# Input stage: the start of the first block reordered, with the adapter set-up moved inside it, split input loads, and part of the weight low halves moved to Pool

A Trainium2 kernel in raw Bass, reviewed for correctness before it was run.

## The reference

~~~python
import numpy as np
import jax
import jax.numpy as jnp
def _softmax(x, axis=-1):
    return jax.nn.softmax(x, axis=axis)
def _gelu(x):
    return jax.nn.gelu(x, approximate=True)
def _silu(x):
    return jax.nn.silu(x)
def _sigmoid(x):
    return jax.nn.sigmoid(x)
def _layernorm(x, axis=-1, eps=1e-05):
    m = jnp.mean(x, axis=axis, keepdims=True)
    v = jnp.var(x, axis=axis, keepdims=True)
    return (x - m) / jnp.sqrt(v + eps)
def _scatter_add(tgt, idx, src, axis=0):
    return tgt.at[idx].add(src)
def _segment_sum(src, seg, n):
    return jax.ops.segment_sum(src, seg, n)
kernel_name = 'mk_sandwich_d1_jaxref_r8_28b76e'
def setup_inputs(seed: int=0):
    np.random.seed(seed)
    _w = jnp.asarray
    def _L0_attn_setup():
        import jax, jax.numpy as jnp
        import numpy as np
        N_HEAD = 32
        ROPE_BASE = 10000.0
        def _rope_cos_sin(T, n_elem, dtype):
            theta = 1.0 / ROPE_BASE ** (jnp.arange(0, n_elem, 2, dtype=dtype) / n_elem)
            seq_idx = jnp.arange(T, dtype=dtype)
            idx_theta = jnp.outer(seq_idx, theta)
            idx_theta2 = jnp.concatenate([idx_theta, idx_theta], axis=-1)
            return (jnp.cos(idx_theta2), jnp.sin(idx_theta2))
        def _apply_rope(x, cos, sin):
            d2 = x.shape[-1] // 2
            rot = jnp.concatenate([-x[..., d2:], x[..., :d2]], axis=-1)
            return x * cos + rot * sin
        key = jax.random.key(seed)
        k1, k2, k3, k4 = jax.random.split(key, 4)
        B, T, C = (1, 256, 512)
        s_in = 1.0 / np.sqrt(C)
        return {'x': jax.random.normal(k1, (B, T, C), jnp.float32), 'w_attn': jax.random.normal(k2, (3 * C, C), jnp.float32) * s_in, 'w_proj': jax.random.normal(k3, (C, C), jnp.float32) * s_in, 'adapter_wte': jax.random.normal(k4, (10, C), jnp.float32), 'gating': jnp.ones((1,), jnp.float32)}
    _L0_attn_in = _L0_attn_setup()
    def _L0_ffn_setup():
        import jax, jax.numpy as jnp
        import numpy as np
        D = 512
        F = 1376
        B, S = (4, 256)
        key = jax.random.key(seed)
        k_x, k_g, k_u, k_d = jax.random.split(key, 4)
        scale = 0.02
        return {'x': jax.random.normal(k_x, (B, S, D), dtype=jnp.float32), 'W_gate': jax.random.normal(k_g, (F, D), dtype=jnp.float32) * scale, 'W_up': jax.random.normal(k_u, (F, D), dtype=jnp.float32) * scale, 'W_down': jax.random.normal(k_d, (D, F), dtype=jnp.float32) * scale}
    _L0_ffn_in = _L0_ffn_setup()
    _d = {'L0_attn_x': _L0_attn_in['x'], 'L0_attn_w_attn': _L0_attn_in['w_attn'], 'L0_attn_w_proj': _L0_attn_in['w_proj'], 'L0_attn_adapter_wte': _L0_attn_in['adapter_wte'], 'L0_attn_gating': _L0_attn_in['gating'], 'L0_ffn_W_gate': _L0_ffn_in['W_gate'], 'L0_ffn_W_up': _L0_ffn_in['W_up'], 'L0_ffn_W_down': _L0_ffn_in['W_down']}
    _x0 = _d['L0_attn_x']
    _d['L0_attn_x'] = jax.random.normal(jax.random.fold_in(jax.random.key(seed), 1), (2, 1024, 512), dtype=_x0.dtype)
    del _x0
    return _d
def reference(L0_attn_x, L0_attn_w_attn, L0_attn_w_proj, L0_attn_adapter_wte, L0_attn_gating, L0_ffn_W_gate, L0_ffn_W_up, L0_ffn_W_down):
    def _L0_attn_ref(x, w_attn, w_proj, adapter_wte, gating):
        import jax, jax.numpy as jnp
        import numpy as np
        N_HEAD = 32
        ROPE_BASE = 10000.0
        def _rope_cos_sin(T, n_elem, dtype):
            theta = 1.0 / ROPE_BASE ** (jnp.arange(0, n_elem, 2, dtype=dtype) / n_elem)
            seq_idx = jnp.arange(T, dtype=dtype)
            idx_theta = jnp.outer(seq_idx, theta)
            idx_theta2 = jnp.concatenate([idx_theta, idx_theta], axis=-1)
            return (jnp.cos(idx_theta2), jnp.sin(idx_theta2))
        def _apply_rope(x, cos, sin):
            d2 = x.shape[-1] // 2
            rot = jnp.concatenate([-x[..., d2:], x[..., :d2]], axis=-1)
            return x * cos + rot * sin
        B, T, C = x.shape
        H = N_HEAD
        hd = C // H
        qkv = jnp.einsum('btc,oc->bto', x, w_attn)
        q, k, v = jnp.split(qkv, 3, axis=-1)
        q = q.reshape(B, T, H, hd).transpose(0, 2, 1, 3)
        k = k.reshape(B, T, H, hd).transpose(0, 2, 1, 3)
        v = v.reshape(B, T, H, hd).transpose(0, 2, 1, 3)
        cos, sin = _rope_cos_sin(T, hd, x.dtype)
        q = _apply_rope(q, cos, sin)
        k = _apply_rope(k, cos, sin)
        scores = jnp.einsum('bhqd,bhkd->bhqk', q, k) / jnp.sqrt(jnp.asarray(hd, x.dtype))
        causal = jnp.tril(jnp.ones((T, T), bool))
        scores = jnp.where(causal, scores, jnp.asarray(-jnp.inf, x.dtype))
        attn = jax.nn.softmax(scores, axis=-1)
        y = jnp.einsum('bhqk,bhkd->bhqd', attn, v)
        aT = adapter_wte.shape[0]
        prefix = adapter_wte[None]
        aqkv = jnp.einsum('btc,oc->bto', prefix, w_attn)
        _, ak, av = jnp.split(aqkv, 3, axis=-1)
        ak = ak.reshape(1, aT, H, hd).transpose(0, 2, 1, 3)
        av = av.reshape(1, aT, H, hd).transpose(0, 2, 1, 3)
        ascores = jnp.einsum('bhqd,xhkd->bhqk', q, ak) / jnp.sqrt(jnp.asarray(C, x.dtype))
        ascores = gating[0] * jax.nn.softmax(ascores.astype(jnp.float32), axis=-1).astype(q.dtype)
        y = y + jnp.einsum('bhqk,xhkd->bhqd', ascores, av)
        y = y.transpose(0, 2, 1, 3).reshape(B, T, C)
        return jnp.einsum('btc,oc->bto', y, w_proj)
    def _L0_ffn_ref(x, W_gate, W_up, W_down):
        import jax, jax.numpy as jnp
        import numpy as np
        D = 512
        F = 1376
        B, S = (4, 256)
        out_shape = x.shape[:-1] + (W_down.shape[0],)
        xt = x.reshape(-1, x.shape[-1])
        up = xt @ W_up.T
        gate = jax.nn.silu(xt @ W_gate.T)
        y = gate * up @ W_down.T
        return y.reshape(out_shape)
    x = L0_attn_x
    x = x + _layernorm(_L0_attn_ref(_layernorm(x, axis=-1), L0_attn_w_attn, L0_attn_w_proj, L0_attn_adapter_wte, L0_attn_gating), axis=-1)
    x = x + _layernorm(_L0_ffn_ref(_layernorm(x, axis=-1), L0_ffn_W_gate, L0_ffn_W_up, L0_ffn_W_down), axis=-1)
    return x
_drawn_inputs = setup_inputs
def setup_inputs(seed=0):
    import zlib
    import numpy as np
    out = dict(_drawn_inputs(seed))
    spreads = {}
    factors = {}
    for name, (base, spread) in spreads.items():
        noise = np.random.default_rng([zlib.crc32(name.encode()), seed]).standard_normal(out[name].shape)
        drawn = base * np.exp(spread * noise) if base else spread * noise
        out[name] = jnp.asarray(drawn.astype(out[name].dtype))
    for name, factor in factors.items():
        out[name] = (out[name] * factor).astype(out[name].dtype)
    return out
~~~

## The kernel before

This version passed the check below.

Parts that the change does not touch are left out, as marked.

~~~python
import concourse.bass as bass
from concourse import mybir
from concourse.alu_op_type import AluOpType as ALU
from contextlib import ExitStack
F32 = mybir.dt.float32
F32R = mybir.dt.float32r
BF16 = mybir.dt.bfloat16
ACT = mybir.ActivationFunctionType
AX = mybir.AxisListType
P = 128
B, T, C = 2, 1024, 512
H, D = 32, 16
HALF = D // 2
F = 1376
AT = 10
BLK = 512
NB = B * T // BLK
HB = T // BLK
TT = BLK // P
NT = B * T // P
CC = C // P
HG = 4
NHG = H // HG
NG = B * NHG
KT = T // P
KQ = 3 * D
KR = 96
VW = D + 1
HT = P // HALF
A8 = 8 * AT
NF = -(-F // P)
FW = [min(P, F - f * P) for f in range(NF)]
W_UP, W_DOWN = CC * F, 2 * CC * F
W_ALL = 2 * CC * F + NF * C
PT = 2
W = PT * P
NP = NT // PT
NPB = NP // B
EARLY_WEIGHTS = 8
EPS = 1e-5
MASKED = -3.0e38
NBUF = 4
NPROB = 6
NS = 3
TURN = 3
LEAD = 11
LAG = 4
PATTERN = "SMPPSMPPSMSMSMSSMSSMSMPPSMMSSMMSPPMSMSMSMSMPPSMMSPPMSMSMSS"
def names(ctx, nc, text):
    out = []
    for word in text.split():
        name, _, k = word.partition("*")
        if k:
            out.append([ctx.enter_context(nc.semaphore(f"{name}{i}")) for i in range(int(k))])
        else:
            out.append(ctx.enter_context(nc.semaphore(name)))
    return out
def wait_alone(engine, passed, sem, value):
    engine.wait_ge(sem, value)
    engine.sem_inc(passed, 1)
def split_matmuls(nc, out, pairs):
    last = None
    for k, (lh, ll, rh, rl) in enumerate(pairs):
# ... lines 64 to 66 left out
    return last
def over(ap, times, axis):
    shape = list(ap.shape)
    shape.insert(axis, times)
    return ap.unsqueeze(axis).to_broadcast(shape)
class Map:
    def __init__(self, nc, at):
        self.nc, self.at, self.start = nc, -(-at // 32) * 32, {}
    def put(self, name, shape, dt=F32):
# ... lines 76 to 102 left out
    for s in range(2):
        r = 64 * s
        engine.dma_start(k_op[buf][r:r + 2 * D].bitcast(F32), k[n, s]).then_inc(op_in[buf], 16)
        engine.dma_start(k_op[buf][r + 2 * D:r + 3 * D].bitcast(F32), k[n, s, 0:D]).then_inc(op_in[buf], 16)
        for c in range(HB):
            engine.dma_start(q_op[buf][r + D:r + 3 * D, c].bitcast(F32), q[n, s, c]).then_inc(op_in[buf], 16)
            engine.dma_start(q_op[buf][r:r + D, c].bitcast(F32), q[n, s, c, 0:D]).then_inc(op_in[buf], 16)
    engine.dma_start(vg[buf][:], d["v_groups"][n]).then_inc(op_in[buf], 16)
def stage_inputs(nc, block, ctx, semctx, passed, d, ident, minus_half, low, place, masks_of, operands, op_sems):
    (x_in, tables_in, wqk_in, wv_in, small_in, w_high, w_low, a8_ready, prep, masks, ad_keys, ad_copied, ad_ps, ad_ready,
     stat_step, x_stats, x_rstd, xn_ready, xT_ps, xT_high, xT_low, qk_ps, roped, rot, high, low_made, parts_out,
     v_ps, v_ready, v_stored, as_ps, as_step, as_sub, as_exp, as_gain, as_prob,
     aT_ps, aT_ready, ya_ps, ya_ready, ya_stored) = names(semctx, nc, """
        x_in*2 tables_in wqk_in wv_in small_in w_high w_low a8_ready prep masks ad_keys ad_copied ad_ps ad_ready
        stat_step x_stats x_rstd xn_ready xT_ps xT_high xT_low qk_ps*2 roped*2 rot*2 high*2 low*2 parts_out*2
        v_ps v_ready*2 v_stored*2 as_ps as_step as_sub as_exp as_gain as_prob
        aT_ps aT_ready ya_ps ya_ready*2 ya_stored*2""")
    ident_h, causal_h = masks_of
    q_op, k_op, vg = operands
    op_const, op_in, mask_const, mask_in = op_sems
    left = {}
    work = low.put("work", [P, 4096])
    wqk_raw = work[:].rearrange("p (c n) -> p c n", c=CC)
    rope_t = work[:].rearrange("p (s k n) -> p s k n", s=2, k=4)
    wv_at = low.at
    part_h, part_l = low.put("part_h", [P, 2, 2, BLK], F32R), low.put("part_l", [P, 2, 2, BLK], F32R)
    wv_raw = nc.alloc_sbuf_tensor_at("wv_raw", [P, CC, C], F32, offset=wv_at)
# ... lines 130 to 155 left out
    a_max = sb("a_max", [P, H])
    a_p = sb("a_p", [P, 2, H, AT])
    a_sum, a_rcp, a_gain = sb("a_sum", [P, H]), sb("a_rcp", [P, H]), sb("a_gain", [P, 2, H])
    a_prob = sb("a_prob", [P, 2, H * AT])
    a_pT = sb("a_pT", [A8, 2, 4, P])
    ya_out = sb("ya_out", [P, 2, C])
    ps_qk = ctx.enter_context(nc.psum_tensor("ps_qk", [P, 4, BLK], F32))
    ps_t = ctx.enter_context(nc.psum_tensor("ps_t", [P, 2, BLK], F32))
    ps_v = ctx.enter_context(nc.psum_tensor("ps_v", [P, C], F32))
    ps_a = ctx.enter_context(nc.psum_tensor("ps_a", [P, BLK], F32))
    @block.sync
    def _(sp):
        sp.dma_start(x[:, 0], d["x"][0]).then_inc(x_in[0], 16)
        for c in range(CC):
            sp.dma_start(wqk_raw[:, c], d["wqk"][:, c]).then_inc(wqk_in, 16)
        sp.dma_start(a_raw[:], d["adapter"]).then_inc(small_in, 16)
        sp.dma_start(gate[:], d["gating"]).then_inc(small_in, 16)
        sp.dma_start(wv_raw[:], d["wv"]).then_inc(wv_in, 16)
        for to, src in (cos[:], d["cos"]), (sin[:], d["sin"]):
            sp.dma_start(to, src).then_inc(tables_in, 16)
        sp.dma_start(x[:, 1], d["x"][1]).then_inc(x_in[1], 16)
        sp.wait_ge(mask_const, 6)
        for half in (ident_h, causal_h):
            sp.dma_start(half[64:P], half[0:64]).then_inc(mask_in, 16)
        for b in range(B):
            for half in range(HB):
                n = b * HB + half
                if n + 2 < NB:
                    sp.wait_ge(xn_ready, n + 1)
                    sp.dma_start(x[:, n % 2], d["x"][n + 2]).then_inc(x_in[n % 2], 16)
                for pair in range(4):
                    s, g = pair % 2, pair % 2
# ... lines 188 to 209 left out
    def _(pool):
        pool.memset(head_of[:], 1.0).then_inc(prep, 1)
        pool.memset(head_row[:], 1.0).then_inc(prep, 1)
        pool.wait_ge(prep, 2)
        pool.affine_select(out=head_of[:], in_=head_of[:], compare_op=ALU.is_ge, fill=0.0, base=0,
                           pattern=[[-HALF, HT], [0, AT]], channel_multiplier=1).then_inc(prep, 1)
        pool.affine_select(out=head_row[:], in_=head_row[:], compare_op=ALU.is_ge, fill=0.0, base=0,
                           pattern=[[-AT, 8], [0, D]], channel_multiplier=1).then_inc(prep, 1)
        pool.wait_ge(prep, 4)
        pool.affine_select(out=head_of[:], in_=head_of[:], compare_op=ALU.is_ge, fill=0.0, base=HALF - 1,
                           pattern=[[HALF, HT], [0, AT]], channel_multiplier=-1).then_inc(masks, 1)
        pool.affine_select(out=head_row[:], in_=head_row[:], compare_op=ALU.is_ge, fill=0.0, base=AT - 1,
                           pattern=[[AT, 8], [0, D]], channel_multiplier=-1).then_inc(masks, 1)
        pool.memset(v_out[:], 1.0).then_inc(masks, 1)
        def rstd_of(n):
            pool.wait_ge(x_stats, n + 1)
            pool.wait_ge(xn_ready, n)
            pool.tensor_tensor(rstd[:], veps[:], minus_half[:], op=ALU.pow).then_inc(x_rstd, 1)
        rstd_of(0)
        build_masks(pool, passed, ident_h, causal_h, mask_const)
        ones_below(pool, passed, k_op[0], op_const[0])
        for b in range(B):
            for half in range(HB):
                n = b * HB + half
                if n == NB - 1:
                    pool.wait_ge(xn_ready, NB)
                    wait_alone(pool, passed, low_made[1], 2 * n)
                    ones_below(pool, passed, k_op[1], op_const[1])
                for pair in range(4):
# ... lines 239 to 243 left out
                    if pair < 2:
                        pool.wait_ge(as_ps, TT * n)
                    pool.tensor_tensor(r[:, 0], rope_t[:, s, 0], rope_t[:, s, 1], op=ALU.subtract)
                    pool.tensor_tensor(r[:, 1], rope_t[:, s, 2], rope_t[:, s, 3], op=ALU.add)\
                        .then_inc(rot[s], 1)
                    if pair == 0 and n + 1 < NB:
                        rstd_of(n + 1)
                    pool.wait_ge(high[s], use + 1)
                    pool.wait_ge(rot[s], use + 1)
                    pool.tensor_tensor(part_l[:, s], r, part_h[:, s].bitcast(F32), op=ALU.subtract)\
                        .then_inc(low_made[s], 1)
    @block.scalar
    def _(act):
        for c in range(CC):
            act.wait_ge(wqk_in, 16 * CC)
            act.activation(wqk_h[:, c], wqk_raw[:, c], ACT.Copy).then_inc(w_high, 1)
        act.wait_ge(small_in, 32)
        act.activation(a_h[:], a_raw[:], ACT.Copy).then_inc(w_high, 1)
        act.wait_ge(wv_in, 16)
        act.activation(wv_h[:], wv_raw[:], ACT.Copy).then_inc(w_high, 1)
        act.wait_ge(w_high, CC + 1)
        act.activation(a8_h[:], over(a_h[:], 8, 2), ACT.Copy).then_inc(a8_ready, 1)
        act.wait_ge(w_low, CC + 1)
        act.activation(a8_l[:], over(a_l[:], 8, 2), ACT.Copy).then_inc(a8_ready, 1)
        act.wait_ge(ad_keys, 1)
        act.activation(ad_k[:], ps_a[0:AT, :], ACT.Copy).then_inc(ad_copied, 1)
        for b in range(B):
            for half in range(HB):
                n = b * HB + half
                for c in range(CC):
                    act.wait_ge(xT_ps, n * CC + c + 1)
                    act.activation(xT_h[:, c], ps_t[:, c % 2], ACT.Copy).then_inc(xT_high, 1)
                if b == 1:
                    act.wait_ge(op_const[half], 2)
                    for s in range(2):
                        act.wait_ge(parts_out[s], 16 * 4 * 2 * HB)
                        act.wait_ge(v_stored[s], 16 * 2 * HB)
                    load_group(act, d, operands, op_in, half)
                def high_of(pair):
                    s, use = pair % 2, n * 2 + pair // 2
                    act.wait_ge(rot[s], use + 1)
                    act.wait_ge(parts_out[s], 64 * use)
                    act.wait_ge(low_made[s], use)
                    act.activation(part_h[:, s], qr[:, 2 * pair:2 * pair + 2] if pair < 2 else kr[:, s],
                                   ACT.Copy).then_inc(high[s], 1)
                def v_of(tt):
                    s, use = tt % 2, n * 2 + tt // 2
                    act.wait_ge(v_ps, n * TT + tt + 1)
                    act.wait_ge(v_stored[s], 16 * use)
                    if tt == 0:
                        act.wait_ge(masks, 3)
                    act.activation(v_out[:, s, :, 0:D], ps_v[:].rearrange("p (h w) -> p h w", h=H),
                                   ACT.Copy).then_inc(v_ready[s], 1)
                def exp_of(tt):
                    act.wait_ge(as_sub, n * TT + tt + 1)
                    act.activation(a_p[:, tt % 2], a_p[:, tt % 2], ACT.Exp, scale=C ** -0.5)\
                        .then_inc(as_exp, 1)
                def pT_of(tt):
                    act.wait_ge(aT_ps, n * TT + tt + 1)
                    act.activation(a_pT[:, tt % 2], ps_t[0:A8, 0].rearrange("p (g t) -> p g t", g=4),
                                   ACT.Copy).then_inc(aT_ready, 1)
                def ya_of(tt):
                    s, use = tt % 2, n * 2 + tt // 2
                    act.wait_ge(ya_ps, n * TT + tt + 1)
                    act.wait_ge(ya_stored[s], 16 * use)
                    act.activation(ya_out[:, s], ps_t[:, 1], ACT.Copy).then_inc(ya_ready[s], 1)
                for step in (high_of, 0), (high_of, 1), (exp_of, 0), (high_of, 2), (pT_of, 0), (exp_of, 1), \
                        (v_of, 0), (high_of, 3), (exp_of, 2), (ya_of, 0), (pT_of, 1), (v_of, 1), (exp_of, 3), \
                        (ya_of, 1), (pT_of, 2), (v_of, 2), (ya_of, 2), (pT_of, 3), (v_of, 3), (ya_of, 3):
                    step[0](step[1])
    @block.vector
    def _(dve):
        def stats_of(n, at):
            dve.wait_ge(x_in[at], 16 * (n // 2 + 1))
            for tt in range(TT):
                nc.vector.bn_stats(stats[:, tt], x[:, at, tt]).then_inc(stat_step, 1)
            dve.wait_ge(xn_ready, n)
            wait_alone(dve, passed, stat_step, 2 * TT * n + TT)
            for tt in range(TT):
                nc.vector.bn_aggr(meanvar[:, tt], stats[:, tt]).then_inc(stat_step, 1)
            dve.wait_ge(stat_step, 2 * TT * n + 2 * TT)
            dve.wait_ge(x_rstd, n)
            nc.vector.tensor_scalar(veps[:], meanvar[:, :, 1], EPS, None, ALU.add).then_inc(x_stats, 1)
        def normalize(n, at):
            dve.wait_ge(x_rstd, n + 1)
            dve.wait_ge(xT_ps, CC * n)
            for tt in range(TT):
                last = nc.vector.tensor_scalar(xn[:, tt], x[:, at, tt], meanvar[:, tt, 0:1], rstd[:, tt:tt + 1],
                                               ALU.subtract, ALU.mult)
            last.then_inc(xn_ready, 1)
        stats_of(0, 0)
        normalize(0, 0)
        for c in range(CC):
            dve.wait_ge(w_high, c + 1)
            nc.vector.tensor_tensor(wqk_l[:, c], wqk_raw[:, c], wqk_h[:, c].bitcast(F32),
                                    op=ALU.subtract).then_inc(w_low, 1)
        dve.wait_ge(w_high, CC + 1)
        nc.vector.tensor_tensor(a_l[:], a_raw[:], a_h[:].bitcast(F32), op=ALU.subtract).then_inc(w_low, 1)
        dve.wait_ge(w_high, CC + 2)
        nc.vector.tensor_tensor(wv_l[:], wv_raw[:], wv_h[:].bitcast(F32), op=ALU.subtract).then_inc(w_low, 1)
        dve.wait_ge(masks, 2)
        dve.wait_ge(ad_ps, 1)
        nc.vector.tensor_tensor(av[:], ps_v[0:A8, :].rearrange("p (g n) -> p g n", g=4),
                                over(head_row[:].rearrange("p h w -> p (h w)"), 4, 1),
                                op=ALU.mult).then_inc(ad_ready, 1)
        dve.wait_ge(ad_ps, 2)
        for t in range(4):
            last = nc.vector.tensor_tensor(ak[:, t], over(ps_t[:, 0, 16 * t:16 * t + AT], HT, 1), head_of[:],
                                           op=ALU.mult)
        last.then_inc(ad_ready, 1)
        dve.wait_ge(tables_in, 32)
        for b in range(B):
            for half in range(HB):
                n = b * HB + half
                for c in range(CC):
                    dve.wait_ge(xT_high, n * CC + c + 1)
                    nc.vector.tensor_tensor(xT_l[:, c], ps_t[:, c % 2], xT_h[:, c].bitcast(F32),
                                            op=ALU.subtract).then_inc(xT_low, 1)
                def rope(pair):
                    s, use = pair % 2, n * 2 + pair // 2
                    cols = slice(half * BLK, (half + 1) * BLK)
                    dve.wait_ge(qk_ps[s], use + 1)
                    dve.wait_ge(rot[s], use)
                    if pair < 2:
                        dve.wait_ge(w_low, CC)
                    for k, (half_tile, table) in enumerate(((0, cos), (1, sin), (1, cos), (0, sin))):
                        last = nc.vector.tensor_tensor(rope_t[:, s, k], ps_qk[:, 2 * s + half_tile],
                                                       table[:, cols], op=ALU.mult)
                    last.then_inc(roped[s], 1)
                def center(tt):
                    m = n * TT + tt
                    dve.wait_ge(as_ps, m + 1)
                    scores = ps_a[:, 0:H * AT].rearrange("p (h a) -> p h a", a=AT)
                    nc.vector.tensor_reduce(a_max[:], scores, axis=AX.X, op=ALU.max).then_inc(as_step, 1)
                    dve.wait_ge(as_step, 3 * m + 1)
# ... lines 379 to 381 left out
                def weigh(tt):
# ... lines 383 to 386 left out
                    dve.wait_ge(as_step, 3 * m + 2)
                    nc.vector.reciprocal(a_rcp[:], a_sum[:]).then_inc(as_step, 1)
                    dve.wait_ge(as_step, 3 * m + 3)
                    nc.vector.tensor_scalar(a_gain[:, tt % 2], a_rcp[:], gate[:, 0:1], None, ALU.mult)\
                        .then_inc(as_gain, 1)
                    dve.wait_ge(as_gain, m + 1)
                    dve.wait_ge(aT_ps, n * TT + max(tt - 1, 0))
                    nc.vector.tensor_tensor(a_prob[:, tt % 2].rearrange("p (h a) -> p h a", a=AT), a_p[:, tt % 2],
                                            over(a_gain[:, tt % 2], AT, 2), op=ALU.mult).then_inc(as_prob, 1)
                rope(0)
                if n + 1 < NB:
                    stats_of(n + 1, (n + 1) % 2)
                rope(1)
                if n + 1 < NB:
                    normalize(n + 1, (n + 1) % 2)
                rope(2)
                center(0)
                weigh(0)
                rope(3)
                if n == NB - 1:
                    left["adapter_center"], left["adapter_weigh"] = center, weigh
                    break
                for tt in range(1, TT):
                    center(tt)
                    weigh(tt)
    @block.tensor
    def _(pe):
        pe.wait_ge(w_low, CC + 1)
        split_matmuls(nc, ps_a[0:AT, :], [(a_h[:, c], a_l[:, c], wqk_h[:, c, C:2 * C], wqk_l[:, c, C:2 * C])
                                          for c in range(CC)]).then_inc(ad_keys, 1)
        pe.wait_ge(w_low, CC + 2)
        pe.wait_ge(a8_ready, 2)
        split_matmuls(nc, ps_v[0:A8, :],
                      [(a8_h[:, c].rearrange("p h a -> p (h a)"), a8_l[:, c].rearrange("p h a -> p (h a)"),
                        wv_h[:, c], wv_l[:, c]) for c in range(CC)]).then_inc(ad_ps, 1)
        pe.wait_ge(ad_copied, 1)
        for t in range(4):
            last = nc.tensor.transpose(ps_t[:, 0, t * 16:t * 16 + AT], ad_k[:, t * P:(t + 1) * P], ident[0:AT, 0:AT])
        last.then_inc(ad_ps, 1)
        pe.wait_ge(ad_ready, 2)
        for b in range(B):
            for half in range(HB):
                n = b * HB + half
                pe.wait_ge(xn_ready, n + 1)
                for c in range(CC):
                    if c == 0:
                        pe.wait_ge(aT_ready, TT * n)
                    elif c == 1:
                        pe.wait_ge(ya_ready[1], 2 * n)
                    else:
                        pe.wait_ge(xT_low, CC * n + c - 1)
                    for tt in range(TT):
                        last = nc.tensor.transpose(ps_t[:, c % 2, tt * P:(tt + 1) * P],
                                                   xn[:, tt, c * P:(c + 1) * P], ident[:])
                    last.then_inc(xT_ps, 1)
                def qk(pair, halves=(0, 1)):
                    s, use = pair % 2, n * 2 + pair // 2
                    pe.wait_ge(roped[s], use)
                    for hf in halves:
                        for c in range(CC):
                            if pair == 0 and hf == 0:
                                pe.wait_ge(xT_low, CC * n + c + 1)
                            cols = slice((2 * pair + hf) * P, (2 * pair + hf + 1) * P)
                            for k, (w, xt) in enumerate(((wqk_h, xT_h), (wqk_h, xT_l), (wqk_l, xT_h))):
                                last = nc.tensor.matmul(ps_qk[:, 2 * s + hf], w[:, c, cols], xt[:, c],
                                                        start=c == k == 0, stop=c == CC - 1 and k == 2)
                    if halves[-1] == 1:
                        last.then_inc(qk_ps[s], 1)
                def values(tt):
                    if tt == 0:
                        pe.wait_ge(v_ready[1], 2 * n)
                    else:
                        pe.wait_ge(v_ready[(tt - 1) % 2], 2 * n + (tt - 1) // 2 + 1)
                    rows = slice(tt * P, (tt + 1) * P)
                    split_matmuls(nc, ps_v[:], [(xT_h[:, c, rows], xT_l[:, c, rows], wv_h[:, c], wv_l[:, c])
                                                for c in range(CC)]).then_inc(v_ps, 1)
                def a_scores(tt):
                    if tt == 0:
                        pe.wait_ge(rot[0], 2 * n + 1)
                        pe.wait_ge(rot[1], 2 * n + 1)
                    pe.wait_ge(as_sub, n * TT + tt)
                    rows = slice(tt * P, (tt + 1) * P)
                    for g in range(2):
                        for hf in range(2):
                            last = nc.tensor.matmul(ps_a[:, g * HT * AT:(g + 1) * HT * AT],
                                                    qr[:, 2 * g + hf, rows],
                                                    ak[:, 2 * g + hf].rearrange("p h a -> p (h a)"),
                                                    start=hf == 0, stop=hf == 1)
                    last.then_inc(as_ps, 1)
# ... lines 476 to 495 left out
                if n == NB - 1:
                    for pair in range(3):
                        qk(pair)
                    qk(3, (0,))
                    a_scores(0)
                    qk(3, (1,))
                    left["values"], left["a_scores"], left["a_transpose"], left["a_values"] = \
                        values, a_scores, a_transpose, a_values
                    break
                for step in (qk, 0), (qk, 1), (qk, 2), (qk, 3, (0,)), (a_scores, 0), (qk, 3, (1,)), \
                        (a_scores, 1), (a_transpose, 0), (values, 0), (a_scores, 2), (a_values, 0), (a_transpose, 1), (values, 1), \
                        (a_scores, 3), (a_values, 1), (a_transpose, 2), (values, 2), (a_values, 2), \
                        (a_transpose, 3), (values, 3), (a_values, 3):
                    step[0](*step[1:])
    return left, {"qk": (qk_ps[1], 2 * NB), "rope": (roped, 2 * NB), "rot": (rot, 2 * NB), "high": (high, 2 * NB),
            "low": (low_made, 2 * NB), "parts": (parts_out, 16 * 4 * 2 * NB),
            "v_stored": (v_stored, 16 * 2 * NB), "ya_stored": (ya_stored, 16 * 2 * NB), "xn": (xT_ps, CC * NB), "v": (v_ps, TT * NB),
            "v_out": (v_ready, 2 * NB), "pT": (aT_ready, TT * NB), "ya": (ya_ps, TT * NB), "ya_out": (ya_ready, 2 * NB),
            "scores": (as_ps, TT * NB), "centered": (as_sub, TT * NB)}
# ... lines 515 to 546 left out
def stage_attention(nc, block, ctx, semctx, passed, d, ident, projection, place, start, masks_of, operands, op_sems, last_block, done, tail):
# ... lines 548 to 555 left out
    NU, NK = len(units), len(chunks)
# ... lines 557 to 588 left out
    ps_m = ctx.enter_context(nc.psum_tensor("ps_m", [P, 2, 2, BLK], F32))
    ps_s = ctx.enter_context(nc.psum_tensor("ps_s", [P, NS, BLK], F32))
    ps_y = ctx.enter_context(nc.psum_tensor("ps_y", [P, BLK], F32))
# ... lines 592 to 718 left out
    def _(act):
        def take_y(n, c):
            act.wait_ge(pv, NU * n + units.index((c, TT * (c + 1) - 1)) + 1)
            if n:
                act.wait_ge(y_out[c], 16 * n)
            act.activation(y_sb[:, c], ps_y[:], ACT.Copy).then_inc(y_ready, 1)
        highs = {(NG - 2, 9): 0, (NG - 2, 11): 1, (NG - 1, 2): 2, (NG - 1, 11): 3}
        act.wait_ge(m_ready, 1)
        place_maxima(act, 0, 0, 1)
        inputs_done(act, "high", "low", "scores", "v")
        for n in range(NG):
            if n == 1:
                inputs_done(act, "ya", "rot")
                act.activation(heads[:].rearrange("p (h w) -> p h w", w=D), over(ident[0:KR, 0:H], D, 2), ACT.Copy)
                act.wait_ge(wp_in, 16)
                act.activation(wp_h[:], wp_raw[:], ACT.Copy).then_inc(wp_high, 1)
            for u in range(NU):
                v = NU * n + u
# ... lines 737 to 751 left out
    def _(dve):
        def maximum(g):
            n, k = order[g]
            c, i, pairs, lo, keys = chunks[k]
            if c == 0 and i == 0 and n:
                dve.wait_ge(a_ps, at[(n - 1, "turn", 0)] + 1)
            if c == 1 and i == TT and lo == 0 and pairs[0] == 0 and n:
                dve.wait_ge(a_ps, at[(n - 1, "turn", 1)] + 1)
            scores = ps_m[:, g % 2].rearrange("p s (k n) -> p s k n", k=len(pairs))[:, :, :, 0:keys]
            to = neg_far if lo else neg[:, c]
# ... lines 762 to 764 left out
        def join_far(n):
            dve.wait_ge(a_read, at[(n, NK - 1)] + 1)
            nc.vector.tensor_tensor(neg[:, 1], neg[:, 1], neg_far[:], op=ALU.min).then_inc(m_step, 1)
        def turned(g):
# ... lines 769 to 775 left out
            nc.vector.tensor_tensor(row[:, c, 1].bitcast(F32R), ps_m[0:16, g % 2, 0, 0:P], row[:, c, 0],
                                    op=ALU.subtract).then_inc(m_ready, 1)
            dve.wait_ge(m_ready, HB * n + c + 1)
            dve.sem_inc(a_read, 1)
# ... lines 780 to 826 left out
    def _(pe):
# ... lines 828 to 851 left out
        def turn(g):
            n, _, c = order[g]
            free_slot(g)
            if c == 0:
                pe.wait_ge(a_read, at[(n, c0_end)] + 1)
            else:
                pe.wait_ge(m_step, n + 1)
# ... lines 859 to 954 left out
class Tail:
# ... lines 956 to 989 left out
    def load_y(self, sp, m, parts=range(CC)):
# ... lines 991 to 993 left out
        for c in parts:
            heads_c = slice(b * H + c * (H // CC), b * H + (c + 1) * (H // CC))
            sp.dma_start(self.y_of(m)[:, c], self.d["y_heads"][heads_c, 0:D, at]).then_inc(self.y_in[m % NPB], 16)
    def load_ya(self, sp, m):
        b, at = m // NPB, slice(m % NPB * W, (m % NPB + 1) * W)
        if m >= 2:
            sp.wait_ge(self.y_sum, m - 1)
        sp.dma_start(self.ya[m % 2][:], self.d["ya"][b, :, :, at]).then_inc(self.ya_in[m % 2], 16)
    def load_x(self, sp, m):
        if m:
# ... lines 1004 to 1010 left out
    def load_weights(self, sp, i):
        f, part = divmod(i, 3)
        if i >= 4:
            sp.wait_ge(self.w_low, i - 3)
        if part < 2:
            src = self.d["w_ffn"][:, part * CC * F:(part + 1) * CC * F].rearrange("p (c n) -> p c n", c=CC)
# ... lines 1017 to 1036 left out
    def divide(self, dve, m):
        dve.wait_ge(self.y_in[m % NPB], 16 * CC * (m // NPB + 1))
        dve.wait_ge(self.over_ps, m + 1)
        self.nc.vector.tensor_tensor(self.y_of(m), self.y_of(m), self.ps_r(m), op=ALU.mult).then_inc(self.y_div, 1)
    def low(self, dve, m):
        dve.wait_ge(self.y_high, m + 1)
        self.nc.vector.tensor_tensor(self.y_l[:, m % 2], self.y_of(m), self.y_h[:, m % 2].bitcast(F32),
                                     op=ALU.subtract).then_inc(self.y_low, 1)
    def statistics(self, dve, m):
        s = m % 2
# ... lines 1047 to 1074 left out
    def weights_high(self, dve, i):
        n = FW[i // 3] if i % 3 < 2 else P
        dve.wait_ge(self.raw_in[i % 4], 16 * (i // 4 + 1))
        self.nc.vector.tensor_copy(self.w_h[i][:, :, 0:n], self.raw[:, i % 4, :, 0:n]).then_inc(self.w_high, 1)
    def weights_low(self, dve, i):
        n = FW[i // 3] if i % 3 < 2 else P
        if i < EARLY_WEIGHTS:
            dve.wait_ge(self.w_high, i + 1)
        else:
            dve.wait_ge(self.w_high_act, i - EARLY_WEIGHTS + 1)
        self.nc.vector.tensor_tensor(self.w_l[i][:, :, 0:n], self.raw[:, i % 4, :, 0:n],
                                     self.w_h[i][:, :, 0:n].bitcast(F32), op=ALU.subtract).then_inc(self.w_low, 1)
    def add_adapter(self, pool, m):
        pool.wait_ge(self.y_div, m + 1)
# ... lines 1089 to 1105 left out
    def high(self, act, m):
        act.wait_ge(self.y_sum, m + 1)
        if m >= 2:
            act.wait_ge(self.o_ps, m - 1)
        act.activation(self.y_h[:, m % 2], self.y_of(m), ACT.Copy).then_inc(self.y_high, 1)
    def normalize_act(self, act, m):
        s = m % 2
# ... lines 1113 to 1118 left out
    def weights_high_act(self, act, i):
        n = FW[i // 3] if i % 3 < 2 else P
        act.wait_ge(self.raw_in[i % 4], 16 * (i // 4 + 1))
        act.activation(self.w_h[i][:, :, 0:n], self.raw[:, i % 4, :, 0:n], ACT.Copy).then_inc(self.w_high_act, 1)
    def spread(self, pe, m, half):
        if half == 0:
# ... lines 1125 to 1254 left out
def stage_feed_forward(nc, block, tail, semctx, passed, d, ident, minus_half):
# ... lines 1256 to 1260 left out
    AHEAD = 6
# ... lines 1262 to 1307 left out
    def high(act, n, c):
        act.wait_ge(f_ps, CC * n + c + 1)
        act.activation(xT_h[:, (n + 1) % 2, c], ps_f[:, c % 2], ACT.Copy).then_inc(f_high, 1)
    def low(dve, n, c):
        dve.wait_ge(f_high, CC * n + c + 1)
        nc.vector.tensor_tensor(xT_l[(n + 1) % 2][:, c], ps_f[:, c % 2], xT_h[:, (n + 1) % 2, c].bitcast(F32),
                                op=ALU.subtract).then_inc(f_low, 1)
    tail.f_stats, tail.f_inverse_deviation, tail.f_normalize = stats, inverse_deviation, normalize
    tail.f_transposes, tail.f_high_of, tail.f_low_of = transposes, high, low
    yield
    @block.sync
    def _(sp):
        for n in range(NB):
# ... lines 1321 to 1326 left out
            if n == 0:
                for i in range(EARLY_WEIGHTS + 4, 3 * NF):
                    tail.load_weights(sp, i)
                sp.wait_ge(tail.w_low, 3 * NF)
            x1_halves, out_halves = [d[name].rearrange("(m k) p c -> m p k c", k=2) for name in ("x1", "out")]
            for half in range(2):
# ... lines 1333 to 1353 left out
    def _(act):
        for n in range(NB):
            for f in range(NF):
# ... lines 1357 to 1368 left out
                if i >= 2:
                    act.wait_ge(dn, i - 1)
                act.activation(hT_h[0:w, i % 2], hf[0:w, i % 2], ACT.Copy).then_inc(h_high, 1)
                if n + 1 < NB and 0 <= f - AHEAD < CC:
                    high(act, n + 1, f - AHEAD)
    @block.vector
    def _(dve):
        for n in range(NB):
            for f in range(NF):
# ... lines 1378 to 1380 left out
                if i >= 2:
                    dve.wait_ge(h_low, i - 1)
                nc.vector.tensor_tensor(hf[0:w, i % 2], sl[0:w, i % 2], ps_u[0:w], op=ALU.mult).then_inc(h_mul, 1)
                dve.wait_ge(h_high, i + 1)
                nc.vector.tensor_tensor(hT_l[0:w, i % 2], hf[0:w, i % 2], hT_h[0:w, i % 2].bitcast(F32),
                                        op=ALU.subtract).then_inc(h_low, 1)
                if n == 0:
                    for p in range(EARLY_WEIGHTS + 3 * f, min(EARLY_WEIGHTS + 3 * f + 3, 3 * NF)):
# ... lines 1389 to 1410 left out
            for tt in range(TT):
# ... lines 1412 to 1414 left out
                nc.vector.tensor_scalar(zz[:, s], ps_d[:, tt], dmv[:, tt, 0:1], drs[:, tt:tt + 1],
                                        ALU.subtract, ALU.mult).then_inc(zz_ready[s], 1)
                if s == 1:
                    dve.wait_ge(zz_ready[1], use + 1)
# ... lines 1419 to 1423 left out
    def _(pe):
        def into_width(n, f, out, part):
            i, w = 3 * f + part, FW[f]
            if n == 0:
                pe.wait_ge(tail.w_low, i + 1)
            k = (n + 1) % 2
            return split_matmuls(nc, out[0:w], [(tail.w_h[i][:, c, 0:w], tail.w_l[i][:, c, 0:w], xT_h[:, k, c], xT_l[k][:, c])
                                                for c in range(CC)])
        def down(n, f):
# ... lines 1433 to 1435 left out
            if n == 0:
                pe.wait_ge(tail.w_low, 3 * f + 3)
            if f == 0:
                if n:
# ... lines 1440 to 1466 left out
def build(nc, x, wqk, wv, wp, w_ffn, adapter, gating, cos, sin, out):
    with ExitStack() as ctx:
        def dram(name, shape, dt=F32):
            return nc.dram_tensor(name, shape, dt, kind="Internal").ap()
# ... lines 1471 to 1490 left out
        ident = ctx.enter_context(nc.sbuf_tensor("ident", [P, P], F32))
        minus_half = ctx.enter_context(nc.sbuf_tensor("minus_half", [P, TT], F32))
        const, passed = names(ctx, nc, "const passed")
        with nc.Block() as block:
            @block.gpsimd
            def _(pool):
                pool.memset(ident[:], 0.0).then_inc(const, 1)
                pool.memset(minus_half[:], -0.5)
                pool.wait_ge(const, 1)
# ... lines 1500 to 1502 left out
        projection = [ctx.enter_context(nc.sbuf_tensor(name, shape, dt)) for name, shape, dt in (
            ("wp_high", [P, CC, C], F32R), ("wp_low", [P, CC, C], F32R))]
        inv, z = [ctx.enter_context(nc.sbuf_tensor(name, shape, F32)) for name, shape in (
            ("inv", [P, B * T]), ("z", [P, 2, TT // 2, C]))]
        heads_at = nc.sbuf_base
        projection += [ctx.enter_context(nc.sbuf_tensor("heads", [KR, C], F32)), inv,
                       ctx.enter_context(nc.sbuf_tensor("sums", [NPB * H, B, W], F32))]
# ... lines 1510 to 1520 left out
        with ExitStack() as pieces:
            def bank(name, shape):
                return pieces.enter_context(nc.psum_tensor(name, shape, F32))
# ... lines 1524 to 1526 left out
        with ExitStack() as blocks:
            def bank(name, shape):
                return blocks.enter_context(nc.psum_tensor(name, shape, F32))
# ... lines 1530 to 1539 left out
def kernel(**inputs):
# ... lines 1541 to 1553 left out
    tables = {"cos": np.tile(np.cos(angle).T, (HT, 1)).astype(np.float32),
              "sin": np.tile(np.sin(angle).T, (HT, 1)).astype(np.float32)}
# ... lines 1556 to 1566 left out
    args = {n: nc.dram_tensor(f"in_{n}", v.shape, F32, kind="ExternalInput").ap() for n, v in arrays.items()}
    args["out"] = nc.dram_tensor("out", (B * T, C), F32, kind="ExternalOutput").ap()
# ... lines 1569 to 1572 left out
~~~

## The change

The change shortens the time before the first block's transposes and QK products can start. The first x block and the QK weights arrive in pieces, each with its own semaphore, and Pool makes the low halves of two of the four weight chunks. The adapter's keys and values, which used to be finished before any block began, are now computed between the first block's QK products. Each first consumer of a piece waits only for the piece it reads.

~~~diff
--- before.py
+++ after.py
@@ -108,13 +108,13 @@
             engine.dma_start(q_op[buf][r + D:r + 3 * D, c].bitcast(F32), q[n, s, c]).then_inc(op_in[buf], 16)
             engine.dma_start(q_op[buf][r:r + D, c].bitcast(F32), q[n, s, c, 0:D]).then_inc(op_in[buf], 16)
     engine.dma_start(vg[buf][:], d["v_groups"][n]).then_inc(op_in[buf], 16)
 def stage_inputs(nc, block, ctx, semctx, passed, d, ident, minus_half, low, place, masks_of, operands, op_sems):
-    (x_in, tables_in, wqk_in, wv_in, small_in, w_high, w_low, a8_ready, prep, masks, ad_keys, ad_copied, ad_ps, ad_ready,
+    (x_in, x_first_in, tables_in, wqk_in, wv_in, small_in, w_high, w_low, w_low_pool, a8_ready, prep, masks, ad_keys, ad_copied, ad_ps, ad_ready,
      stat_step, x_stats, x_rstd, xn_ready, xT_ps, xT_high, xT_low, qk_ps, roped, rot, high, low_made, parts_out,
      v_ps, v_ready, v_stored, as_ps, as_step, as_sub, as_exp, as_gain, as_prob,
      aT_ps, aT_ready, ya_ps, ya_ready, ya_stored) = names(semctx, nc, """
-        x_in*2 tables_in wqk_in wv_in small_in w_high w_low a8_ready prep masks ad_keys ad_copied ad_ps ad_ready
+        x_in*2 x_first_in*4 tables_in wqk_in*4 wv_in small_in w_high w_low w_low_pool a8_ready prep masks ad_keys ad_copied ad_ps ad_ready
         stat_step x_stats x_rstd xn_ready xT_ps xT_high xT_low qk_ps*2 roped*2 rot*2 high*2 low*2 parts_out*2
         v_ps v_ready*2 v_stored*2 as_ps as_step as_sub as_exp as_gain as_prob
         aT_ps aT_ready ya_ps ya_ready*2 ya_stored*2""")
     ident_h, causal_h = masks_of
@@ -164,11 +164,12 @@
     ps_v = ctx.enter_context(nc.psum_tensor("ps_v", [P, C], F32))
     ps_a = ctx.enter_context(nc.psum_tensor("ps_a", [P, BLK], F32))
     @block.sync
     def _(sp):
-        sp.dma_start(x[:, 0], d["x"][0]).then_inc(x_in[0], 16)
+        for tt in range(TT):
+            sp.dma_start(x[:, 0, tt], d["x"][0, :, tt]).then_inc(x_first_in[tt], 16)
         for c in range(CC):
-            sp.dma_start(wqk_raw[:, c], d["wqk"][:, c]).then_inc(wqk_in, 16)
+            sp.dma_start(wqk_raw[:, c], d["wqk"][:, c]).then_inc(wqk_in[c], 16)
         sp.dma_start(a_raw[:], d["adapter"]).then_inc(small_in, 16)
         sp.dma_start(gate[:], d["gating"]).then_inc(small_in, 16)
         sp.dma_start(wv_raw[:], d["wv"]).then_inc(wv_in, 16)
         for to, src in (cos[:], d["cos"]), (sin[:], d["sin"]):
@@ -225,8 +226,12 @@
             pool.wait_ge(x_stats, n + 1)
             pool.wait_ge(xn_ready, n)
             pool.tensor_tensor(rstd[:], veps[:], minus_half[:], op=ALU.pow).then_inc(x_rstd, 1)
         rstd_of(0)
+        for c in range(2, CC):
+            pool.wait_ge(w_high, c + 1)
+            pool.tensor_tensor(wqk_l[:, c], wqk_raw[:, c], wqk_h[:, c].bitcast(F32), op=ALU.subtract)\
+                .then_inc(w_low_pool, 1)
         build_masks(pool, passed, ident_h, causal_h, mask_const)
         ones_below(pool, passed, k_op[0], op_const[0])
         for b in range(B):
             for half in range(HB):
@@ -253,27 +258,32 @@
                     pool.tensor_tensor(part_l[:, s], r, part_h[:, s].bitcast(F32), op=ALU.subtract)\
                         .then_inc(low_made[s], 1)
     @block.scalar
     def _(act):
+        def adapter_operands():
+            act.wait_ge(small_in, 32)
+            act.activation(a_h[:], a_raw[:], ACT.Copy).then_inc(w_high, 1)
+            act.wait_ge(wv_in, 16)
+            act.activation(wv_h[:], wv_raw[:], ACT.Copy).then_inc(w_high, 1)
+            act.wait_ge(w_high, CC + 1)
+            act.activation(a8_h[:], over(a_h[:], 8, 2), ACT.Copy).then_inc(a8_ready, 1)
+            act.wait_ge(w_low, 3)
+            act.activation(a8_l[:], over(a_l[:], 8, 2), ACT.Copy).then_inc(a8_ready, 1)
+        def adapter_keys():
+            act.wait_ge(ad_keys, 1)
+            act.activation(ad_k[:], ps_a[0:AT, :], ACT.Copy).then_inc(ad_copied, 1)
         for c in range(CC):
-            act.wait_ge(wqk_in, 16 * CC)
+            act.wait_ge(wqk_in[c], 16)
             act.activation(wqk_h[:, c], wqk_raw[:, c], ACT.Copy).then_inc(w_high, 1)
-        act.wait_ge(small_in, 32)
-        act.activation(a_h[:], a_raw[:], ACT.Copy).then_inc(w_high, 1)
-        act.wait_ge(wv_in, 16)
-        act.activation(wv_h[:], wv_raw[:], ACT.Copy).then_inc(w_high, 1)
-        act.wait_ge(w_high, CC + 1)
-        act.activation(a8_h[:], over(a_h[:], 8, 2), ACT.Copy).then_inc(a8_ready, 1)
-        act.wait_ge(w_low, CC + 1)
-        act.activation(a8_l[:], over(a_l[:], 8, 2), ACT.Copy).then_inc(a8_ready, 1)
-        act.wait_ge(ad_keys, 1)
-        act.activation(ad_k[:], ps_a[0:AT, :], ACT.Copy).then_inc(ad_copied, 1)
         for b in range(B):
             for half in range(HB):
                 n = b * HB + half
                 for c in range(CC):
                     act.wait_ge(xT_ps, n * CC + c + 1)
                     act.activation(xT_h[:, c], ps_t[:, c % 2], ACT.Copy).then_inc(xT_high, 1)
+                if n == 0:
+                    adapter_operands()
+                    act.wait_ge(w_low, 4)
                 if b == 1:
                     act.wait_ge(op_const[half], 2)
                     for s in range(2):
                         act.wait_ge(parts_out[s], 16 * 4 * 2 * HB)
@@ -306,17 +316,23 @@
                     s, use = tt % 2, n * 2 + tt // 2
                     act.wait_ge(ya_ps, n * TT + tt + 1)
                     act.wait_ge(ya_stored[s], 16 * use)
                     act.activation(ya_out[:, s], ps_t[:, 1], ACT.Copy).then_inc(ya_ready[s], 1)
-                for step in (high_of, 0), (high_of, 1), (exp_of, 0), (high_of, 2), (pT_of, 0), (exp_of, 1), \
+                high_of(0)
+                if n == 0:
+                    adapter_keys()
+                for step in (high_of, 1), (exp_of, 0), (high_of, 2), (pT_of, 0), (exp_of, 1), \
                         (v_of, 0), (high_of, 3), (exp_of, 2), (ya_of, 0), (pT_of, 1), (v_of, 1), (exp_of, 3), \
                         (ya_of, 1), (pT_of, 2), (v_of, 2), (ya_of, 2), (pT_of, 3), (v_of, 3), (ya_of, 3):
                     step[0](step[1])
     @block.vector
     def _(dve):
         def stats_of(n, at):
-            dve.wait_ge(x_in[at], 16 * (n // 2 + 1))
+            if n:
+                dve.wait_ge(x_in[at], 16 * (n // 2 + at))
             for tt in range(TT):
+                if n == 0:
+                    dve.wait_ge(x_first_in[tt], 16)
                 nc.vector.bn_stats(stats[:, tt], x[:, at, tt]).then_inc(stat_step, 1)
             dve.wait_ge(xn_ready, n)
             wait_alone(dve, passed, stat_step, 2 * TT * n + TT)
             for tt in range(TT):
@@ -330,29 +346,30 @@
             for tt in range(TT):
                 last = nc.vector.tensor_scalar(xn[:, tt], x[:, at, tt], meanvar[:, tt, 0:1], rstd[:, tt:tt + 1],
                                                ALU.subtract, ALU.mult)
             last.then_inc(xn_ready, 1)
+        def adapter_low():
+            dve.wait_ge(w_high, CC + 1)
+            nc.vector.tensor_tensor(a_l[:], a_raw[:], a_h[:].bitcast(F32), op=ALU.subtract).then_inc(w_low, 1)
+            dve.wait_ge(w_high, CC + 2)
+            nc.vector.tensor_tensor(wv_l[:], wv_raw[:], wv_h[:].bitcast(F32), op=ALU.subtract).then_inc(w_low, 1)
+        def adapter_ready():
+            dve.wait_ge(masks, 2)
+            dve.wait_ge(ad_ps, 1)
+            nc.vector.tensor_tensor(av[:], ps_v[0:A8, :].rearrange("p (g n) -> p g n", g=4),
+                                    over(head_row[:].rearrange("p h w -> p (h w)"), 4, 1),
+                                    op=ALU.mult).then_inc(ad_ready, 1)
+            dve.wait_ge(ad_ps, 2)
+            for t in range(4):
+                last = nc.vector.tensor_tensor(ak[:, t], over(ps_t[:, 0, 16 * t:16 * t + AT], HT, 1), head_of[:],
+                                               op=ALU.mult)
+            last.then_inc(ad_ready, 1)
         stats_of(0, 0)
         normalize(0, 0)
-        for c in range(CC):
+        for c in range(2):
             dve.wait_ge(w_high, c + 1)
             nc.vector.tensor_tensor(wqk_l[:, c], wqk_raw[:, c], wqk_h[:, c].bitcast(F32),
                                     op=ALU.subtract).then_inc(w_low, 1)
-        dve.wait_ge(w_high, CC + 1)
-        nc.vector.tensor_tensor(a_l[:], a_raw[:], a_h[:].bitcast(F32), op=ALU.subtract).then_inc(w_low, 1)
-        dve.wait_ge(w_high, CC + 2)
-        nc.vector.tensor_tensor(wv_l[:], wv_raw[:], wv_h[:].bitcast(F32), op=ALU.subtract).then_inc(w_low, 1)
-        dve.wait_ge(masks, 2)
-        dve.wait_ge(ad_ps, 1)
-        nc.vector.tensor_tensor(av[:], ps_v[0:A8, :].rearrange("p (g n) -> p g n", g=4),
-                                over(head_row[:].rearrange("p h w -> p (h w)"), 4, 1),
-                                op=ALU.mult).then_inc(ad_ready, 1)
-        dve.wait_ge(ad_ps, 2)
-        for t in range(4):
-            last = nc.vector.tensor_tensor(ak[:, t], over(ps_t[:, 0, 16 * t:16 * t + AT], HT, 1), head_of[:],
-                                           op=ALU.mult)
-        last.then_inc(ad_ready, 1)
-        dve.wait_ge(tables_in, 32)
         for b in range(B):
             for half in range(HB):
                 n = b * HB + half
                 for c in range(CC):
@@ -363,10 +380,11 @@
                     s, use = pair % 2, n * 2 + pair // 2
                     cols = slice(half * BLK, (half + 1) * BLK)
                     dve.wait_ge(qk_ps[s], use + 1)
                     dve.wait_ge(rot[s], use)
-                    if pair < 2:
-                        dve.wait_ge(w_low, CC)
+                    if n == 0 and pair < 2:
+                        dve.wait_ge(w_low, 2)
+                        dve.wait_ge(w_low_pool, CC - 2)
                     for k, (half_tile, table) in enumerate(((0, cos), (1, sin), (1, cos), (0, sin))):
                         last = nc.vector.tensor_tensor(rope_t[:, s, k], ps_qk[:, 2 * s + half_tile],
                                                        table[:, cols], op=ALU.mult)
                     last.then_inc(roped[s], 1)
@@ -392,14 +410,19 @@
                     dve.wait_ge(as_gain, m + 1)
                     dve.wait_ge(aT_ps, n * TT + max(tt - 1, 0))
                     nc.vector.tensor_tensor(a_prob[:, tt % 2].rearrange("p (h a) -> p h a", a=AT), a_p[:, tt % 2],
                                             over(a_gain[:, tt % 2], AT, 2), op=ALU.mult).then_inc(as_prob, 1)
+                if n == 0:
+                    adapter_low()
+                    dve.wait_ge(tables_in, 32)
                 rope(0)
                 if n + 1 < NB:
                     stats_of(n + 1, (n + 1) % 2)
                 rope(1)
                 if n + 1 < NB:
                     normalize(n + 1, (n + 1) % 2)
+                if n == 0:
+                    adapter_ready()
                 rope(2)
                 center(0)
                 weigh(0)
                 rope(3)
@@ -410,21 +433,22 @@
                     center(tt)
                     weigh(tt)
     @block.tensor
     def _(pe):
-        pe.wait_ge(w_low, CC + 1)
-        split_matmuls(nc, ps_a[0:AT, :], [(a_h[:, c], a_l[:, c], wqk_h[:, c, C:2 * C], wqk_l[:, c, C:2 * C])
-                                          for c in range(CC)]).then_inc(ad_keys, 1)
-        pe.wait_ge(w_low, CC + 2)
-        pe.wait_ge(a8_ready, 2)
-        split_matmuls(nc, ps_v[0:A8, :],
-                      [(a8_h[:, c].rearrange("p h a -> p (h a)"), a8_l[:, c].rearrange("p h a -> p (h a)"),
-                        wv_h[:, c], wv_l[:, c]) for c in range(CC)]).then_inc(ad_ps, 1)
-        pe.wait_ge(ad_copied, 1)
-        for t in range(4):
-            last = nc.tensor.transpose(ps_t[:, 0, t * 16:t * 16 + AT], ad_k[:, t * P:(t + 1) * P], ident[0:AT, 0:AT])
-        last.then_inc(ad_ps, 1)
-        pe.wait_ge(ad_ready, 2)
+        def adapter_products():
+            pe.wait_ge(w_low, 3)
+            split_matmuls(nc, ps_a[0:AT, :], [(a_h[:, c], a_l[:, c], wqk_h[:, c, C:2 * C], wqk_l[:, c, C:2 * C])
+                                              for c in range(CC)]).then_inc(ad_keys, 1)
+            pe.wait_ge(w_low, 4)
+            pe.wait_ge(a8_ready, 2)
+            split_matmuls(nc, ps_v[0:A8, :],
+                          [(a8_h[:, c].rearrange("p h a -> p (h a)"), a8_l[:, c].rearrange("p h a -> p (h a)"),
+                            wv_h[:, c], wv_l[:, c]) for c in range(CC)]).then_inc(ad_ps, 1)
+        def adapter_transposes():
+            pe.wait_ge(ad_copied, 1)
+            for t in range(4):
+                last = nc.tensor.transpose(ps_t[:, 0, t * 16:t * 16 + AT], ad_k[:, t * P:(t + 1) * P], ident[0:AT, 0:AT])
+            last.then_inc(ad_ps, 1)
         for b in range(B):
             for half in range(HB):
                 n = b * HB + half
                 pe.wait_ge(xn_ready, n + 1)
@@ -445,8 +469,12 @@
                     for hf in halves:
                         for c in range(CC):
                             if pair == 0 and hf == 0:
                                 pe.wait_ge(xT_low, CC * n + c + 1)
+                                if n == 0 and c < 2:
+                                    pe.wait_ge(w_low, c + 1)
+                                elif n == 0:
+                                    pe.wait_ge(w_low_pool, c - 1)
                             cols = slice((2 * pair + hf) * P, (2 * pair + hf + 1) * P)
                             for k, (w, xt) in enumerate(((wqk_h, xT_h), (wqk_h, xT_l), (wqk_l, xT_h))):
                                 last = nc.tensor.matmul(ps_qk[:, 2 * s + hf], w[:, c, cols], xt[:, c],
                                                         start=c == k == 0, stop=c == CC - 1 and k == 2)
@@ -460,8 +488,10 @@
                     rows = slice(tt * P, (tt + 1) * P)
                     split_matmuls(nc, ps_v[:], [(xT_h[:, c, rows], xT_l[:, c, rows], wv_h[:, c], wv_l[:, c])
                                                 for c in range(CC)]).then_inc(v_ps, 1)
                 def a_scores(tt):
+                    if n == tt == 0:
+                        pe.wait_ge(ad_ready, 2)
                     if tt == 0:
                         pe.wait_ge(rot[0], 2 * n + 1)
                         pe.wait_ge(rot[1], 2 * n + 1)
                     pe.wait_ge(as_sub, n * TT + tt)
@@ -501,9 +531,16 @@
                     qk(3, (1,))
                     left["values"], left["a_scores"], left["a_transpose"], left["a_values"] = \
                         values, a_scores, a_transpose, a_values
                     break
-                for step in (qk, 0), (qk, 1), (qk, 2), (qk, 3, (0,)), (a_scores, 0), (qk, 3, (1,)), \
+                qk(0)
+                qk(1)
+                if n == 0:
+                    adapter_products()
+                qk(2)
+                if n == 0:
+                    adapter_transposes()
+                for step in (qk, 3, (0,)), (a_scores, 0), (qk, 3, (1,)), \
                         (a_scores, 1), (a_transpose, 0), (values, 0), (a_scores, 2), (a_values, 0), (a_transpose, 1), (values, 1), \
                         (a_scores, 3), (a_values, 1), (a_transpose, 2), (values, 2), (a_values, 2), \
                         (a_transpose, 3), (values, 3), (a_values, 3):
                     step[0](*step[1:])
~~~

## The check

The check is the build for the chip, then a run in the instruction-level simulator with its race detector on. The run must end, and the outputs must be finite and agree with the reference within bounds. The ways it can end:

A. it passes
B. a data race: two accesses to the same memory (SBUF, PSUM or DRAM) that nothing orders, a PSUM bank conflict among them
C. a semaphore race: a wait that different increments can meet, or an increment or clear that is not ordered with a wait and can change what the wait sees
D. deadlock or hang: instructions wait on each other for ever, whether the build finds the cycle, the simulator stops, or the run times out
E. NaN or inf turns up in an output or on the way
F. wrong values: finite, but they differ from the reference by more than the check allows
G. a read of memory that was never written or still holds another tile's data, or an access out of bounds
H. the build refuses the kernel: no space, an operand or instruction that the hardware rules do not allow, or a check of the builder such as low-precision accumulation
I. the chip stops the program with an error

## The review, before the run

**`work` (`wqk_raw` and `rope_t` alias).** This is the riskiest reuse.
- `rope_t[:, 0]` covers weight chunks 0 and 1, and `rope_t[:, 1]` covers chunks 2 and 3.
- The raw weights are read by ACT (`wqk_h`), by DVE (chunks 0, 1) and now by Pool (chunks 2, 3).
- Before the first two ropes DVE waits `dve.wait_ge(w_low, 2)` and `dve.wait_ge(w_low_pool, CC - 2)`, which is 2.
- Pool's second subtract waited for `w_high` 4, so ACT's four reads are covered too. Later blocks need no wait.

**`wv_raw` and `part_h` alias.** Both hold 2048 floats per partition at `wv_at`. `high_of(0)` now follows `wv_h` closely, but `act.wait_ge(w_low, 4)` stands between, and the fourth `w_low` is DVE's read for `wv_l`. `rot[0]` also implies it, since `rope(0)` follows `adapter_low()`.

**Semaphore counts.**
- `w_low` comes only from DVE: chunks 1, 2, then `a_l` 3, then `wv_l` 4. Every old `CC + 1` or `CC + 2` wait in view became 3 or 4.
- `w_high` comes only from ACT, 1 to 6. `w_low_pool` comes only from Pool, 1 to 2; PE waits for `c - 1`, giving 1 and 2.
- `x_in`: `16 * (n // 2 + at)` gives 16, 16, 32 for n = 1, 2, 3. Slot 0's first load now counts on `x_first_in`, so these are exact.
- `wqk_in[c]` and `x_first_in[tt]` carry one DMA each, so no partial count is trusted.
- The unpacked names and the text are in the same order.

**PSUM.**
- `ps_t[:, 0]`: the adapter transposes come after `qk(0)`, which waited for `xT_low` 4, so ACT's and DVE's reads are over. The next writer is `a_transpose(0)`, after `a_scores(0)` and its `pe.wait_ge(ad_ready, 2)`.
- `ps_a`: ACT copies the keys out, and PE waits for `ad_copied` before the transposes, hence before `a_scores(0)`.
- `ps_v`: DVE's `av` read is under `ad_ready`, which PE waits for before `values(0)`.
- `ps_qk` keeps its `roped` waits. No bank has two unordered engines.

**Deadlock, traced for n = 0.**
- ACT makes the four `wqk_h` from DMAs alone. Pool passes `w_high` 4, then builds the masks that SP awaits; SP has already issued those loads.
- PE transposes, ACT and DVE split, and PE runs `qk(0)`, `qk(1)`.
- ACT's `adapter_operands()` needs `w_low` 3. DVE reaches it after its four `xT_l`, which need only ACT's earlier `xT_h`. DVE's `wv_l` needs `w_high` 6, issued by ACT before that wait.
- `rope(0)` releases Pool's rotation, which releases `high_of(0)`, then `adapter_keys()`.
- `adapter_keys()` needs `ad_keys`, issued after `qk(1)`; `qk(1)` waits for `roped[1]` 0.
- `qk(2)` needs `roped[0]` 1, already given. `adapter_transposes()` needs `ad_copied`, given.
- DVE's `normalize(1)` needs `x_rstd` 2, from Pool in pair 0 after `stats_of(1)`. `adapter_ready()` needs `ad_ps` 2, which depends on nothing later in DVE. `a_scores(0)` then runs. There is no cycle.

**Other orderings.** `tables_in` is waited for before `rope(0)`. `gate` is covered through `w_high` 5. `masks` is awaited before `head_row` and `head_of` are used. The reload of `x[:, 0]` waits for `xn_ready` 1. PE's earlier use of `ident` is ordered through `x_rstd` and `xn_ready`, and `ident` belongs to an earlier block.

**Instruction legality and numerics.** Pool's subtract into `wqk_l` has the same form as its existing `part_l` subtract: float32r output, SBUF operands. It touches no PSUM, as the Trainium skill's PSUM page requires. The arithmetic is unchanged. The slices `x[:, 0, tt]` and `d["x"][0, :, tt]` match the layout that the old whole-block load implied.

**Least trusted.** The allocations left out of view deserve the least trust: a small adapter tensor sharing bytes with a block tensor was safe before and might now overlap in time. The visible adapter scratch uses plain `sb(...)`, and the two visible aliases were handled. Eight more semaphores also go against the 256 in the Trainium skill's overview, of which some are reserved; this stage uses about 60.

Chances: A 88%, B 4%, C 1%, D 2%, E 0.5%, F 1%, G 1%, H 2%, I 0.5%.

Forecast: A

## The result

The version passed the check. It also gave the right result on a Trainium2 chip.

## Why

The pass rests on four orderings. The slips named below are not run.

**Semaphore totals after the split.** In the changed code `w_low` is raised only by DVE: 1 and 2 for chunks 0 and 1, 3 for `a_l`, 4 for `wv_l`. Pool's two subtracts raise `w_low_pool` instead. Had Pool raised `w_low` as well, the value 3 could have meant a weight chunk rather than `a_l`, and `pe.wait_ge(w_low, 3)` would not have named one event.

The wait in `stats_of` changed too. Block 0's load of slot 0 now counts on `x_first_in`, so `x_in[0]` receives one DMA in all: the load of block 2, which SP issues in trip n = 0. `16 * (n // 2 + at)` gives 16, 16 and 32 for n = 1, 2, 3. The old `16 * (n // 2 + 1)` would ask for 32 at n = 2, and DVE would wait for ever.

The QK weight chunks each have their own semaphore, `wqk_in[c]`. The Trainium skill's page "DMA: Bandwidth & Descriptors" says that when two DMAs in flight share a semaphore, the second one's early engine increments can fill the first one's count. Keeping one `wqk_in` and waiting for `16 * (c + 1)` would have invited that.

**Bytes used twice.** `work` holds `wqk_raw` and later `rope_t`. Half `s = 0` of `rope_t` covers chunks 0 and 1, and `s = 1` covers chunks 2 and 3. Pool now reads chunks 2 and 3, so its subtracts must be over before `rope(1)` overwrites them. `dve.wait_ge(w_low_pool, CC - 2)` says so directly; the wait on `qk_ps` implies it too, because PE's `qk(0)` waited for `w_low_pool` 2 before its last matmuls. `wv_raw` has 4 × 512 floats per partition and `part_h` has 2 × 2 × 512 from the same `wv_at`. ACT stops at `act.wait_ge(w_low, 4)`, after DVE's read of `wv_raw`, before `high_of(0)` writes `part_h`.

**PSUM shared with the adapter.** The adapter transposes write `ps_t[:, 0]` after `qk(0)`, which waited for `xT_low` 4. By then both the ACT copies and the DVE subtracts of the x transposes are over. DVE's reads of `ps_v` and `ps_t` in `adapter_ready()` raise `ad_ready`, and PE waits for 2 at the start of `a_scores(0)`. The later users in the step list, `a_transpose(0)` and `values(0)`, follow. ACT's read of `ps_a` is closed by `ad_copied`, which PE awaits before its transposes and so before `a_scores(0)`.

**Circular waits in the first block.** The positions on ACT and DVE are tied together.
- ACT runs its four `xT_h` copies and then `adapter_operands()`. DVE runs its four `xT_l` subtracts and then `adapter_low()`. If `adapter_operands()` had stayed in front of the block loop, ACT would wait for `w_low` 3 with its `xT_h` copies still ahead of it. DVE would wait for `xT_high` with `adapter_low()` still ahead of it. Neither could go on.
- ACT runs `adapter_keys()` before `exp_of(0)`, and DVE runs `adapter_ready()` before `center(0)`. With `adapter_keys()` after `exp_of(0)`, ACT would wait for `as_sub` 1, which `center(0)` makes. DVE would wait earlier, in `adapter_ready()`, for `ad_ps` 2, which needs PE's transposes and so `ad_copied` from ACT.

**Not settled.** The results show that the version passes and is right on the chip. They do not show which waits are strictly needed, and no timing is given, so whether the start became shorter is open.

## On a chip

A simulator pass does not by itself show how the split loads and the Pool subtracts interleave in time on silicon, nor whether the reordering saves time. Here the chip result was also right, which closes the question of values for the runs made. The waits in the code, with one DMA per semaphore for the split loads, are why arrival order should not matter; on speed nothing is shown.

## The review in hindsight

The forecast was right. The deciding step was the trace of the first block over all engines, above all "ACT's `adapter_operands()` needs `w_low` 3. DVE reaches it after its four `xT_l`, which need only ACT's earlier `xT_h`." That closes the likeliest hang. The exact values 16, 16 and 32 for `x_in` closed the next one.

The review also matched the halves of `rope_t` to the weight chunks and so tied the waits for `w_low` 2 and `w_low_pool` 2 to the bytes they guard. It did not say that `qk_ps` already implies both, through PE's waits in `qk(0)`. The concern it left open, small adapter tensors sharing bytes with block tensors, did not come true. No real flaw stands out. It could have said how narrow the place of `adapter_keys()` is: where it stands, before `exp_of(0)`, it works; moved after `exp_of(0)`, the engines would lock.

## What to carry to other kernels

When set-up work moves from before a loop into its first trip, redo the wait graph of that trip across all engines, since a helper placed a few steps earlier or later on one engine can close a cycle. When a semaphore's producers are split between engines or its first load goes to another semaphore, recompute every wait value for every trip. List the buffers and PSUM banks that the moved work shares with the loop, and find for each the wait that now separates the two uses. Give each DMA in flight its own semaphore when pieces are awaited singly.
